# A change to a kernel

A Trainium2 kernel in raw Bass for eight cores. Each change is traced through the code before it is run; then its result is given, and at the end why.

## The inputs

The reference program's inputs, by name, type and shape, before any split over the cores:

~~~text
x: float32 [4, 512, 256]
ctx_1024: float32 [4, 1601, 256]
L0_attn_Wq: float32 [256, 256]
L0_attn_Wk: float32 [256, 256]
L0_attn_Wv: float32 [256, 256]
L0_attn_conv_q: float32 [256, 4]
L0_attn_conv_k: float32 [256, 4]
L0_attn_conv_v: float32 [256, 4]
L0_attn_Wb: float32 [256, 4]
L0_attn_fir_s: float32 [256, 3]
L0_attn_fir_m: float32 [256, 15]
L0_attn_fir_l: float32 [256, 64]
L0_attn_gW1: float32 [5376, 512]
L0_attn_gb1: float32 [512]
L0_attn_gW2: float32 [512, 20]
L0_attn_gb2: float32 [20]
L0_attn_log_tau: float32 [4]
L0_attn_eps_logit: float32 [4, 5]
L0_attn_norm_w: float32 [64]
L0_attn_Wo: float32 [256, 256]
L0_xattn_Wk: float32 [256, 256]
L0_xattn_Wv: float32 [256, 256]
L0_xattn_bv: float32 [256]
L0_xattn_Wq: float32 [256, 256]
L0_xattn_bq: float32 [256]
L0_xattn_Wo: float32 [256, 256]
L0_xattn_bo: float32 [256]
L0_ffn_w_gate: int32 [768, 256]
L0_ffn_w_up: int32 [768, 256]
L0_ffn_w_down: int32 [256, 768]
~~~

## The kernel

This version passes the check below. Parts that the changes do not touch are left out, as marked.

~~~python
from contextlib import ExitStack
import concourse.bass as bass
from concourse import mybir
F32 = mybir.dt.float32
I32 = mybir.dt.int32
ALU = mybir.AluOpType
ACT = mybir.ActivationFunctionType
AX = mybir.AxisListType
P = 128
CORES = 8
NB, L, D, H = 4, 512, 256, 4
DV = D // H
CT = D // P
W, Q = L, L // 2
OWN = W - Q
TW, TQ = W // P, Q // P
C = 64
G = P // C
C2, C4 = C // 2, C // 4
NQ = P // C2
TH = TW * H
STEPS = W // C
OWN_STEP = OWN // C
OWN_STEPS = STEPS - OWN_STEP
CONV_K = 4
FIRS = (3, 15, 64)
NF = len(FIRS)
FB = 8
BLK = Q // FB
WIN = 80
WPB = 4
NWIN = CT * BLK // WPB
NPATH = 5
DELTA, VALUE = 3, 4
NSTAT = 4
HF = 2 * D
HM = HF // P
ROWS = 8
W1_SLOTS = 2
W1_ADDS = 7
S_CTX = 1601
KV = [min(P, S_CTX - P * i) for i in range(-(-S_CTX // P))]
HID = 768
# ... lines 44 to 50 stand in the diff
FILL = {"statistics": 4, "turned statistics": 1, "mixture": 8, "x1": 2}
def sl(buf, p0, n, off, *dims):
    pitch = buf.ap[0][0]
    return bass.AP(buf.tensor, buf.offset + p0 * pitch + off, [[pitch, n]] + [[s, c] for s, c in dims])
# ... lines 55 to 58 left out
CONSTS = P + C + 5
CONV, GB1, GB2, TAU, EPS, NORM, BQ, BV = 0, 24, 28, 48, 52, 72, 73, 75
PARAMS = 77
def build(nc, a, out):
    with ExitStack() as ctx:
        arena = ctx.enter_context(nc.sbuf_tensor("arena", [P, WORDS], F32))
        psum = ctx.enter_context(nc.psum_tensor("psum", [P, 8, 512], F32))
# ... lines 66 to 75 left out
        def bank(i, p0, n, off, *dims):
            return sl(psv, p0, n, 512 * i + off, *dims)
        consts, expand, par = new(CONSTS), new(NPATH * P), new(PARAMS)
# ... lines 79 to 83 left out
        r2q, rq, eye2 = new(TQ * H), new(TQ * H), new(C)
        tau_t, tau_inv, eps_p, eps_keep = new(4 * H), new(H), new(H * NPATH), new(H)
        st = new(TQ * P)
        lg, pr, mx, sm, ms, rms = new(TQ * H * NPATH), new(TQ * H * NPATH), new(TQ * H), new(TQ * H), new(TQ * H), new(TQ * H)
# ... lines 88 to 91 left out
        bv_rep, w1_s = new(CT * P), new(HF)
        w1_part, w2_sb = new(NPATH * HF), new(HM * H * NPATH)
        PT, PH = H * NPATH * DV, NPATH * DV
        paths = new(TQ * PT)
        xT = new(CT * W)
        def path(t, first, count):
            tiles = range(TQ) if t is None else (t,)
            return sl(paths, 0, P, tiles[0] * PT + first * DV, (PH, len(tiles) * H), (DV, count), (1, DV))
# ... lines 100 to 106 stand in the diff
        PW = len(KV) * P
        p_sb, pT = new(TQ * PW, A), new(len(KV) * Q, A + TQ * PW)
        assert A + TQ * PW + len(KV) * Q <= top[0]
        B = top[0]
# ... lines 111 to 114 left out
        uw = new(TW * H * 2 * DV)
# ... lines 116 to 120 left out
        t32_sum, m1_next = (y_v[:, i * TH * C2:(i + 1) * TH * C2] for i in range(2))
# ... lines 122 to 124 left out
        hT = new(HM * Q, B + 3072)
# ... lines 126 to 131 left out
        w1_x, b_vo, bo_row = new(CT * HF), new(D), new(D)
# ... lines 133 to 142 left out
        warm, tap_diag = new(2 * P), new(CONV_K * P)
        warm_set, s_x = sem("warm_set"), [sem(f"x{c}_loaded") for c in range(CT)]
        s_wk, s_wv, s_wq = sem("wk_loaded"), sem("wv_loaded"), sem("wq_loaded")
        s_par, s_const, s_wb, s_expand = sem("params_loaded"), sem("consts_loaded"), sem("wbeta_loaded"), sem("expand_loaded")
        par_dve, par_act = sem("par_dve"), sem("par_act")
# ... lines 148 to 150 left out
        q_tap, q_conv, q_silu, q_squared, qss_mm, rq_step, rq_rooted = (
# ... lines 152 to 154 left out
        k_turned, k_kept, v_turned, v_own, kb_ready, vb_ready = (
# ... lines 156 to 158 left out
        fir_mm, fir_act, fir_dve, fir_sent = sem("fir_mm"), sem("fir_act"), sem("fir_dve"), sem("fir_sent")
        v_kept, v_conv_mm = sem("v_kept"), sem("v_conv_mm")
        made = sem("made")
        SCRATCH_SET, ZEROS_SET, ST_SET, DIAGS, EYE2_MADE = 1, 2, 3, 3 + CONV_K, 4 + CONV_K
# ... lines 163 to 166 left out
        m1n_mm, m1n_kept, m2n_mm, u_all_ready = sem("m1n_mm"), sem("m1n_kept"), sem("m2n_mm"), sem("u_all_ready")
        local_mm, loc_ready = sem("local_mm"), sem("loc_ready")
        uw_mm, uw_act, uw_dve = sem("uw_mm"), sem("uw_act"), sem("uw_dve")
        trans_mm, trans_ready, chain_mm, state_ready = sem("trans_mm"), sem("trans_ready"), sem("chain_mm"), sem("state_ready")
        q_less_mm, q_less_ready, o_local_mm, o_mm, o_ready = (
            sem("q_less_mm"), sem("q_less_ready"), sem("o_local_mm"), sem("o_mm"), sem("o_ready"))
        w1_in = [sem(f"w1_in{i}") for i in range(NPATH)]
        w1_add, w1x_in, w2_in, w1s_mm, w1s_ready = (
# ... lines 175 to 181 stand in the diff
            sem("mix_step"), sem("mixed"), sem("mix_sq"), sem("mix_ss"), sem("mix_root"), sem("mix_inv"), sem("mix_done"))
        on_mm, on_kept = sem("on_mm"), sem("on_kept")
        wo_in, wo_scaled, wo_mm, x_own_in = sem("wo_in"), sem("wo_scaled"), sem("wo_mm"), sem("x_own_in")
# ... lines 185 to 199 left out
        PGROUPS = [(4 * g, min(4, len(KV) - 4 * g)) for g in range(-(-len(KV) // 4))]
# ... lines 201 to 204 left out
        def p_views(n):
            t, g = divmod(n, NP)
            g0, count = PGROUPS[g]
# ... lines 208 to 214 left out
        def conv_y(n):
            proj, ct, size, _ = conv_parts(n)
            return (y_k, y_v, y_q)[proj][:, ct * size:(ct + 1) * size]
        def conv_dst(n):
            proj, ct, size, _ = conv_parts(n)
            return (kT, vT, qT)[proj][:, ct * size:(ct + 1) * size]
        def conv_w(n, k):
            proj, ct, _, _ = conv_parts(n)
# ... lines 223 to 230 left out
        def send_fir(queue, t):
            n = BLK // TQ
            for h in range(H):
                queue.dma_start(sl(paths, 0, P, t * PT + h * PH, (1, NF * DV)),
                                sl(fir, BLK * h + n * t, n, 0, (NF * DV, FB), (1, NF * DV))).then_inc(fir_sent, 16)
        def load_w1(queue, p):
# ... lines 237 to 263 stand in the diff
            load_w1(sp, 0)
            sp.dma_start(expand, a["expand"]).then_inc(s_expand, 16)
            load_w1(sp, 1)
            def load_taps(ct):
                n = P * FB * NF
                sp.dma_start(sl(taps, 0, WIN, ct * n, (1, n)), a["taps"][:, ct * n:(ct + 1) * n]).then_inc(taps_in, 16)
            load_taps(0)
            load_taps(1)
            sp.wait_ge(m2_mm, 1)
            sp.wait_ge(w1_add, W1_ADDS)
            load_w1(sp, 2)
            sp.wait_ge(w1_add, 2 * W1_ADDS)
# ... lines 276 to 278 left out
            sp.wait_ge(w1_add, 3 * W1_ADDS)
            load_w1(sp, 4)
            sp.wait_ge(fir_act, FGROUPS // 2)
# ... lines 282 to 349 left out
        def _(act):
# ... lines 351 to 354 left out
            def load_table(function):
                i = next(tables)
                act.activation(scratch[:, i:i + 1], scratch[:, 0:1], function)
# ... lines 358 to 380 left out
            act.activation(eps_p, par[:, EPS:EPS + H * NPATH], ACT.Tanh, scale=0.5).then_inc(par_act, 1)
            act.wait_ge(projected, 4)
            act.activation(conv_y(3), bank(PROJ_BANK[3], 0, P, 0, (1, W)), ACT.Copy).then_inc(v_kept, 1)
            def keep_win(w):
                ct, b = divmod(w, NWIN // CT)
                act.wait_ge(win_mm, w + 1)
                act.activation(sl(win, 0, WIN, ct * P * BLK + b * WPB, (BLK, P), (1, WPB)),
                               bank(WIN_BANK[w % 2], 0, WIN, 0, (1, P), (P, WPB)), ACT.Copy).then_inc(win_kept, 1)
            act.wait_ge(v_conv_mm, 1)
            act.activation(conv_dst(3), bank(PROJ_BANK[3], 0, P, 0, (1, W)), ACT.Silu).then_inc(silu_done, 1)
            for n in (4, 5):
                act.wait_ge(projected, n + 1)
                act.activation(conv_y(n), q_src(n, 0), ACT.Copy, scale=conv_w(n, CONV_K - 1)).then_inc(q_tap, 1)
            for i in range(2):
                act.wait_ge(k_turned, i + 1)
                act.activation(k_tok[:, i * 2 * D:(i + 1) * 2 * D], bank(4 + i, 0, P, 0, (1, 2 * D)), ACT.Copy).then_inc(k_kept, 1)
# ... lines 397 to 424 stand in the diff
            def keep_fir(u):
                act.wait_ge(fir_mm, u + 1)
                src, dst = fir_views(u)
# ... lines 428 to 461 stand in the diff
            act.activation(pr, lg, ACT.Exp).then_inc(exp_done, 1)
            load_table(ACT.Sqrt)
            for i, w in enumerate((w_qk, w_vo)):
                act.wait_ge(fold_mm, i + 1)
                act.activation(w, bank(6 + i, 0, P, 0, (1, 512)), ACT.Copy).then_inc(fold_kept, 1)
            act.wait_ge(fold_mm, 3)
            act.activation(bqk, bank(5, 0, P, 0, (1, CT)), ACT.Copy).then_inc(fold_kept, 1)
            def square_mix(t):
                act.wait_ge(mixed, t + 1)
                act.activation(sq_mix[:, t * D:(t + 1) * D], mix[:, t * D:(t + 1) * D], ACT.Square).then_inc(mix_sq, 1)
# ... lines 472 to 483 left out
            def keep_qk(t):
                act.wait_ge(qk_mm, t + 1)
                for ct in range(CT):
                    act.activation(qk[:, ct * Q + t * P:ct * Q + (t + 1) * P], bank(QK_BANK[t], 0, P, ct * P, (1, P)), ACT.Identity,
                                   bias=bqk[:, ct:ct + 1]).then_inc(qk_kept, 1)
# ... lines 489 to 537 left out
            for n in range(TQ * FT):
# ... lines 539 to 543 left out
                act.activation(sl(sg, 0, P, n % SG * P, (1, P)), bank(FFN_BANK[n], 0, P, 0, (1, P)), ACT.Silu).then_inc(silu_g, 1)
            load_table(ACT.Sqrt)
            for t in range(TQ):
                root_ln(2 * TQ + t)
        @block.tensor
        def _(pe):
# ... lines 550 to 555 stand in the diff
                proj, ct, size, before = conv_parts(n)
                pe.wait_ge((s_wk, s_wv, s_wq)[proj], 16)
# ... lines 558 to 619 left out
            def windows(count):
                for w in range(done_win[0], done_win[0] + count):
                    ct, b = divmod(w, NWIN // CT)
# ... lines 623 to 625 left out
                        pe.wait_ge(silu_done, 4)
                    if w >= 2:
# ... lines 628 to 633 stand in the diff
                    last.then_inc(win_mm, 1)
                done_win[0] += count
            done_fir = [0]
            HALF = FCH // 2
            def filters(halves):
                for i in range(done_fir[0], done_fir[0] + halves):
                    u, half = divmod(i, 2)
                    if i == 0:
                        pe.wait_ge(win_kept, NWIN)
# ... lines 643 to 650 stand in the diff
                            last = pe.matmul(bank(FIR_BANK[u], BLK * h, BLK, j * FB * NF, (1, FB * NF)),
                                             sl(win, 0, WIN, c * BLK, (1, BLK)), sl(taps, 0, WIN, c * FB * NF, (1, FB * NF)),
                                             start=True, stop=True, skip_group_check=True)
# ... lines 654 to 661 stand in the diff
                last = pe.matmul(bank(4, C2 * q, C2, th * C4, (1, C4)), sl(a32, C2 * q, C2, th * C2, (1, C2)),
                                 sl(u32, C2 * q, C2, th * C2 + C4, (1, C4)), start=True, stop=True, skip_group_check=True)
# ... lines 664 to 667 left out
            for i in range(TH * NQ):
                th, q = divmod(i, NQ)
                last = pe.matmul(bank(4, C2 * q, C2, (TH + th) * C4, (1, C4)), sl(t32, C2 * q, C4, th * C2, (1, C2)),
                                 sl(m1, C2 * q, C4, th * C4, (1, C4)), start=True, stop=True, skip_group_check=True)
            last.then_inc(m2_mm, 1)
# ... lines 673 to 678 stand in the diff
                th, g = divmod(i, G)
                last = pe.matmul(bank(6, C * g, C2, th * C2, (1, C2)), sl(a_next, C * g + C2, C2, th * C2, (1, C2)),
# ... lines 681 to 686 stand in the diff
                th, g = divmod(i, G)
                last = pe.matmul(bank(4, C * g, C2, th * C2, (1, C2)), sl(t32_sum, C * g, C2, th * C2, (1, C2)),
                                 sl(m1_next, C * g, C2, th * C2, (1, C2)), start=True, stop=True, skip_group_check=True)
            last.then_inc(m2n_mm, 1)
            turn(vT, (2, 3), 7, v_turned)
            windows(NWIN - done_win[0])
# ... lines 693 to 701 left out
            def local_products(parity):
                pe.wait_ge(q_silu, 1)
                pe.wait_ge(win_kept, NWIN)
                pe.wait_ge(local_mm, parity)
                for h in range(parity, H, 2):
                    ct, p0 = by_head_pair(h)
                    for t in range(TQ):
                        for g in range(G):
                            last = pe.matmul(bank(5, C * g, C, (parity * TQ * CT + t * CT + ct) * C, (1, C)),
                                             sl(kT, p0, DV, ct * W + (TW - TQ + t) * P + g * C, (1, C)),
                                             sl(qT, p0, DV, ct * Q + t * P + g * C, (1, C)), start=True, stop=True,
                                             skip_group_check=True)
                last.then_inc(local_mm, 1)
            def states_within(t):
                pe.wait_ge(vb_ready, t // 2 + 1)
# ... lines 717 to 721 left out
                if t == 2:
                    pe.wait_ge(rq_step, 1)
                if t == 3:
                    pe.wait_ge(v_own, 1)
                for h in range(H):
# ... lines 727 to 741 stand in the diff
            pe.wait_ge(uw_act, 2)
            pe.wait_ge(uw_dve, 2)
            for n in range(1, STEPS - 1):
                t, r0 = chunk(n)
                i, at = trans_at(n)
                for h in range(H):
                    ct, p0 = by_head_pair(h)
                    last = pe.matmul(bank(i, p0, DV, at + ct * DV, (1, DV)), sl(uw, r0, C, uw_of(t, h, 1), (1, DV)),
                                     sl(k_tok, r0, C, t * D + h * DV, (1, DV)), start=True, stop=True, skip_group_check=True)
            last.then_inc(trans_mm, 1)
            for n in range(STEPS - 1):
                t, r0 = chunk(n)
                i, at = state_bank(n)
# ... lines 755 to 763 stand in the diff
                t, r0 = chunk(n)
                for h in range(H):
                    ct, p0 = by_head_pair(h)
                    last = pe.matmul(bank(4 + n % G, p0, DV, own_columns(n) + ct * C, (1, C)), sl(uw, r0, C, uw_of(t, h, 1), (1, DV)),
                                     sl(al_loc, r0, C, ((t - TW + TQ) * H + h) * C, (1, C)), start=True, stop=True,
                                     skip_group_check=True)
                return last
            def outputs_local(n):
# ... lines 772 to 780 stand in the diff
                pe.wait_ge(state_ready, n)
# ... lines 782 to 788 stand in the diff
            def next_state(n):
                pe.wait_ge(state_ready, n)
                i, at = state_bank(n)
                for h in range(H):
                    ct, p0 = by_head_pair(h)
# ... lines 794 to 814 stand in the diff
                    m, k = divmod(i, CT)
                    if i == 0:
# ... lines 817 to 850 stand in the diff
            for t in range(TQ):
                last = pe.transpose(bank(7, 0, P, t * P, (1, P)), st[:, t * P:(t + 1) * P], ident)
            last.then_inc(st_mm, 1)
            keep_warm(6, FILL["turned statistics"])
# ... lines 855 to 867 stand in the diff
            pe.wait_ge(fold_in, 64)
            def fold(i, x, y):
                for m in range(CT):
                    for k in range(CT):
                        last = pe.matmul(bank(6 + i, 0, P, m * D, (1, D)), sl(x, 0, P, k * D + m * P, (1, P)),
                                         sl(y, 0, P, k * D, (1, D)), start=(k == 0), stop=(k == CT - 1),
                                         skip_group_check=True)
# ... lines 875 to 998 left out
        def _(dve):
# ... lines 1000 to 1079 left out
            def scale_v(i):
                dve.wait_ge(v_turned, i + 1)
                dve.tensor_tensor(sl(vk, 0, P, uw_of(2 * i, 0, 0), (2 * DV, 2 * H), (1, DV)), bank((2, 7)[i], 0, P, 0, (DV, 2 * H), (1, DV)),
                                  sl(s1, 0, P, 2 * i * H, (1, 2 * H), (0, DV)), ALU.mult).then_inc(vb_ready, 1)
            def conv_q(n):
                first = 3 * (CONV_K - 2) + (n - 2 * CT) * (CONV_K - 2)
                dve.wait_ge(q_tap, n - 2 * CT + 1)
                for k in range(1, CONV_K):
                    if k > 1:
                        dve.wait_ge(tap_step, first + k - 1)
                    dve.scalar_tensor_tensor(out=conv_y(n), in0=q_src(n, k), scalar=conv_w(n, CONV_K - 1 - k), in1=conv_y(n),
                                             op0=ALU.mult, op1=ALU.add).then_inc(tap_step if k < CONV_K - 1 else q_conv, 1)
            def mask_local():
                dve.wait_ge(local_mm, 2)
                n = TQ * CT
                dve.tensor_tensor(sl(al_loc, 0, P, 0, (C, 2), (2 * C, n), (1, C)), bank(5, 0, P, 0, (n * C, 2), (C, n), (1, C)),
                                  sl(consts, 0, P, M_INCL, (0, 2), (0, n), (1, C)), ALU.mult).then_inc(loc_ready, 1)
            dve.wait_ge(m1_mm, 1)
            dve.tensor_copy(m1, bank(4, 0, P, 0, (1, TH * C4))).then_inc(m1_kept, 1)
            dve.wait_ge(next_mm, 1)
# ... lines 1100 to 1121 stand in the diff
            dve.wait_ge(s_step, 4)
# ... lines 1123 to 1129 stand in the diff
            dve.wait_ge(rq_step, 1)
            dve.reciprocal(r2q, r2q).then_inc(rq_step, 1)
            def keep_uw(t):
                dve.wait_ge(uw_mm, UW_ORDER.index(t) + 1)
                dve.tensor_copy(uw[:, t * 512:(t + 1) * 512], bank(4 + t, 0, P, 0, (1, 512))).then_inc(uw_dve, 1)
            def keep_fir(u):
                dve.wait_ge(fir_mm, u + 1)
                src, dst = fir_views(u)
                dve.tensor_copy(dst, src).then_inc(fir_dve, 1)
            keep_uw(2)
            keep_fir(1)
# ... lines 1141 to 1217 stand in the diff
            def by_tile(x, n):
                return sl(x, 0, P, 0, (n, TQ), (1, n))
            def both(x, n, first=0):
                return sl(x, 0, P, first, (0, TQ), (1, n))
# ... lines 1222 to 1228 stand in the diff
            dve.wait_ge(gate_step, 2)
            dve.tensor_tensor(lg3, lg3, each(mx), ALU.subtract).then_inc(gate_step, 1)
            dve.wait_ge(gate_step, 3)
            dve.wait_ge(par_dve, 7)
            dve.tensor_tensor(sl(lg, 0, P, 0, (H * NPATH, TQ), (NPATH, H), (1, NPATH)),
                              sl(lg, 0, P, 0, (H * NPATH, TQ), (NPATH, H), (1, NPATH)),
                              sl(tau_inv, 0, P, 0, (0, TQ), (1, H), (0, NPATH)), ALU.mult).then_inc(gate_step, 1)
            dve.wait_ge(exp_done, 1)
            dve.tensor_reduce(sm, pr3, AX.X, ALU.add).then_inc(gate_step, 1)
# ... lines 1238 to 1240 left out
            dve.tensor_tensor(by_tile(mx, H), by_tile(mx, H), both(eps_keep, H), ALU.mult).then_inc(gate_step, 1)
            dve.wait_ge(gate_step, 7)
            dve.tensor_tensor(pr3, pr3, each(mx), ALU.mult).then_inc(gate_step, 1)
# ... lines 1244 to 1362 left out
    h, kind = row // 32, row // 8 % NSTAT
    expand = np.zeros((P, NPATH, P), np.float32)
# ... lines 1365 to 1412 left out
~~~

## The check

Each version is built for the chip and then run in the instruction-level simulator with its race detector on. The run must end, and the outputs must be finite and agree with the reference within bounds. A version can fail by a data race, a semaphore race, a deadlock, NaN or inf, wrong values, a read of memory that it has not written, or a refusal by the build. The simulator fills memory that was never written with NaN and refuses most reads of bytes that still belong to an earlier tile.

## Change 1, to the kernel above

~~~diff
--- before.py
+++ after.py
@@ -44,7 +44,8 @@
 FT = HID // P
 SG = 4
 L2_EPS, LN_EPS = 1e-6, 1e-5
-WARM = 5
+WARM = 6
+FILLED_WINDOWS = (2, 8, 12)
 WORDS = 53200
 FCH = 16
 FGROUPS = DV // FCH
@@ -100,7 +101,7 @@
         A = top[0]
         y_k, y_v, qT, y_q = new(CT * W), new(CT * W), new(CT * Q), new(CT * Q)
         kT, vT, k_tok, vk = new(CT * W), new(CT * W), new(CT * W), new(2 * CT * W)
-        sq_fir, sq_o, sq_v = y_k, vk[:, 0:512], vk[:, 512:1024]
+        sq_fir, sq_o, sq_v = y_k, vk[:, 0:512], y_v[:, 0:512]
         sq_fir = sl(y_k, 0, P, 0, (1, TQ * H * NF * DV))
         mix, sq_mix = kT[:, 0:512], kT[:, 512:1024]
         onT, statsT = vT[:, 0:CT * Q], vT[:, CT * Q:CT * Q + Q]
@@ -175,7 +176,7 @@
             sem("w1_add"), sem("w1x_in"), sem("w2_in"), sem("w1s_mm"), sem("w1s_ready"))
         sq_ready, stat_sum, sqrt_st, st_mm, statsT_ready = (
             sem("sq_ready"), sem("stat_sum"), sem("sqrt_st"), sem("st_mm"), sem("statsT_ready"))
-        SQ_V, SQ_FIR, SQ_O, ALL_SUMS = 1, 2, 3, 6 + 3 * TQ
+        SQ_V, SQ_FIR, SQ_O, ALL_SUMS = 1, 2, 2, 3 + 6 * TQ
         hid_mm, hid_act, lg_mm = sem("hid_mm"), sem("hid_act"), sem("lg_mm")
         gate_step, exp_done = sem("gate_step"), sem("exp_done")
         mix_step, mixed, mix_sq, mix_ss, mix_root, mix_inv, mix_done = (
@@ -237,27 +238,29 @@
             s = p % W1_SLOTS
             queue.dma_start(sl(w1_raw, 0, P, s * ROWS * HF, (1, ROWS * HF)),
                             dr(a["gW1"], (D + p * ROWS * P) * HF, (ROWS * HF, P), (1, ROWS * HF))).then_inc(w1_in[p], 16)
-        FIR_BANK, WIN_BANK = (3, 0, 1, 2), (5, 3)
+        FIR_BANK, WIN_BANK = (3, 0, 2, 3), (5, 3)
         def fir_views(u):
             return (bank(FIR_BANK[u], 0, P, 0, (1, FB), (FB, NF), (FB * NF, FCH)),
                     sl(fir, 0, P, u * FCH, (NF * DV, FB), (DV, NF), (1, FCH)))
         def state(n):
             return states[:, (n - 1) * CT * DV:n * CT * DV]
         def state_bank(n):
-            return 6 + n % G, n // G * CT * DV
+            return (6 + n % G, n // G * CT * DV) if n else (0, 0)
         def trans_at(n):
             return 4 + n % G, (n - 1) // 2 * CT * DV
         def uw_of(t, h, w):
             return t * H * 2 * DV + h * 2 * DV + w * DV
         UW_ORDER = (0, 2, 3, 1)
+        HID_BANK, W1S_BANK = (0, 4, 5, 1), 1
+        O_BANK = (4, 2)
         ON_BANK, WO_BANK, X1T_BANK, QK_BANK = (0, 4), (1, 5), (2, 6), (3, 7)
         FFN_BANK = (0, 1, 2, 4, 5, 6, 0, 1, 2, 3, 4, 5)
         block = ctx.enter_context(nc.Block())
         @block.sync
         def _(sp):
+            sp.dma_start(par, a["params"]).then_inc(s_par, 16)
             for ct in range(CT):
                 sp.dma_start(sl(xT, 0, P, ct * W, (1, W)), a["xT"][ct * P:(ct + 1) * P, :]).then_inc(s_x[ct], 16)
-            sp.dma_start(par, a["params"]).then_inc(s_par, 16)
             sp.dma_start(sl(w_beta, 0, P, 0, (H, CT), (1, H)),
                          a["Wb"].rearrange("(c p) n -> p c n", p=P)).then_inc(s_wb, 16)
             sp.dma_start(consts, a["consts"]).then_inc(s_const, 16)
@@ -397,28 +400,36 @@
             load_table(ACT.Sqrt)
             act.wait_ge(s_step, 2)
             act.activation(rn, r2, ACT.Sqrt).then_inc(rooted, 1)
-            for w in range(6):
+            for w in range(4):
                 keep_win(w)
+            load_table(ACT.Silu)
+            keep_win(4)
+            keep_win(5)
             act.wait_ge(m1n_mm, 1)
             act.activation(sl(m1_next, 2 * C2, C2, 0, (1, TH * C2)), bank(6, 2 * C2, C2, 0, (1, TH * C2)), ACT.Copy
                            ).then_inc(m1n_kept, 1)
             keep_win(6)
+            act.wait_ge(q_conv, 2)
+            act.activation(qT, y_q, ACT.Silu).then_inc(q_silu, 1)
             keep_win(7)
             act.wait_ge(made, ZEROS_SET)
             act.wait_ge(m2n_mm, 1)
             act.activation(sl(u_all, 2 * C2, C2, 3 * C2, (P, TH), (1, C2)), bank(4, 2 * C2, C2, 0, (C2, TH), (1, C2)), ACT.Copy
                            ).then_inc(u_all_ready, 1)
-            for w in range(8, 14):
-                keep_win(w)
-            load_table(ACT.Silu)
-            act.wait_ge(q_conv, 2)
-            act.activation(qT, y_q, ACT.Silu).then_inc(q_silu, 1)
-            for w in range(14, NWIN):
+            for w in range(8, NWIN):
                 keep_win(w)
             act.wait_ge(q_silu, 1)
             act.activation(y_q, qT, ACT.Square).then_inc(q_squared, 1)
             act.wait_ge(vb_ready, 2)
             act.activation(path(None, VALUE, 1), bank(7, 0, P, 0, (DV, TQ * H), (1, DV)), ACT.Copy).then_inc(v_own, 1)
+            act.wait_ge(v_own, 1)
+            act.activation(sq_v, path(None, VALUE, 1), ACT.Square).then_inc(sq_ready, 1)
+            load_table(ACT.Exp)
+            act.wait_ge(par_dve, 1)
+            act.activation(tau_t[:, H:2 * H], tau_t[:, 0:H], ACT.Exp, scale=-1.0).then_inc(par_act, 1)
+            act.wait_ge(par_act, 2)
+            act.activation(tau_t[:, 2 * H:3 * H], tau_t[:, H:2 * H], ACT.Ln, bias=1.0).then_inc(par_act, 1)
+            load_table(ACT.Sqrt)
             def keep_uw(t):
                 act.wait_ge(uw_mm, UW_ORDER.index(t) + 1)
                 act.activation(uw[:, t * 512:(t + 1) * 512], bank(4 + t, 0, P, 0, (1, 512)), ACT.Copy).then_inc(uw_act, 1)
@@ -428,34 +439,27 @@
                 act.activation(dst, src, ACT.Copy).then_inc(fir_act, 1)
             keep_fir(0)
             keep_uw(0)
+            act.wait_ge(rq_step, 2)
+            act.activation(rq, r2q, ACT.Sqrt).then_inc(rq_rooted, 1)
             keep_uw(3)
             keep_fir(2)
-            act.wait_ge(uw_mm, TW)
-            act.activation(sq_v, path(None, VALUE, 1), ACT.Square).then_inc(sq_ready, 1)
             act.wait_ge(fir_act, FGROUPS // 2)
             act.wait_ge(fir_dve, FGROUPS // 2)
             send_fir(act, 1)
-            load_table(ACT.Exp)
-            act.wait_ge(par_dve, 1)
-            act.activation(tau_t[:, H:2 * H], tau_t[:, 0:H], ACT.Exp, scale=-1.0).then_inc(par_act, 1)
-            act.wait_ge(par_act, 2)
-            act.activation(tau_t[:, 2 * H:3 * H], tau_t[:, H:2 * H], ACT.Ln, bias=1.0).then_inc(par_act, 1)
-            load_table(ACT.Sqrt)
-            act.wait_ge(rq_step, 2)
-            act.activation(rq, r2q, ACT.Sqrt).then_inc(rq_rooted, 1)
             act.wait_ge(fir_sent, 16 * TQ * H)
             act.activation(sq_fir, path(None, 0, NF), ACT.Square).then_inc(sq_ready, 1)
-            act.wait_ge(o_ready, 2)
-            act.activation(sq_o, path(None, DELTA, 1), ACT.Square).then_inc(sq_ready, 1)
+            for t in range(TQ):
+                act.wait_ge(o_ready, 2 * (t + 1))
+                act.activation(sq_o[:, t * D:(t + 1) * D], path(t, DELTA, 1), ACT.Square).then_inc(sq_ready, 1)
             act.wait_ge(w1s_mm, 1)
-            act.activation(w1_s, bank(3, 0, P, 0, (1, HF)), ACT.Copy).then_inc(w1s_ready, 1)
+            act.activation(w1_s, bank(W1S_BANK, 0, P, 0, (1, HF)), ACT.Copy).then_inc(w1s_ready, 1)
             act.wait_ge(stat_sum, ALL_SUMS)
             act.activation(sl(st, 0, P, 3, (32, TQ * H), (NSTAT, NPATH)), sl(st, 0, P, 1, (32, TQ * H), (NSTAT, NPATH)), ACT.Sqrt
                            ).then_inc(sqrt_st, 1)
             load_table(ACT.Gelu)
             for m in range(HM):
                 act.wait_ge(hid_mm, m + 1)
-                act.activation(hT[:, m * Q:(m + 1) * Q], bank(m, 0, P, 0, (1, Q)), ACT.Gelu, bias=par[:, GB1 + m:GB1 + m + 1]
+                act.activation(hT[:, m * Q:(m + 1) * Q], bank(HID_BANK[m], 0, P, 0, (1, Q)), ACT.Gelu, bias=par[:, GB1 + m:GB1 + m + 1]
                                ).then_inc(hid_act, 1)
             load_table(ACT.Exp)
             act.wait_ge(gate_step, 4)
@@ -550,6 +554,10 @@
             def keep_warm(into, times=1):
                 for _ in range(times):
                     pe.matmul(bank(into, 0, P, 0, (1, 2 * P)), warm[:, 0:P], warm, start=True, stop=True, skip_group_check=True)
+            def fill(into, times=1):
+                for _ in range(times):
+                    pe.matmul(bank(into, 0, P, 0, (1, 4 * P)), warm[:, 0:P], sl(warm, 0, P, 0, (0, 2), (1, 2 * P)), start=True,
+                              stop=True, skip_group_check=True)
             pe.wait_ge(warm_set, 1)
             keep_warm(5, WARM)
             def project(n):
@@ -628,6 +636,8 @@
                         pe.wait_ge(win_kept, w - 1)
                     if b == 0:
                         pe.wait_ge(silu_done, 3 + ct)
+                    if w in FILLED_WINDOWS:
+                        fill(WIN_BANK[w % 2])
                     for i in range(WPB):
                         first = OWN + FB * (b * WPB + i + 1) - WIN
                         last = pe.transpose(bank(WIN_BANK[w % 2], 0, WIN, i * P, (1, P)), sl(vT, 0, P, ct * W + first, (1, WIN)), ident)
@@ -643,8 +653,10 @@
                         pe.wait_ge(taps_in, 16 * CT)
                     if u == 1:
                         pe.wait_ge(q_conv, 2)
+                    if u == 2:
+                        pe.wait_ge(vb_ready, 1)
                     if u == 3:
-                        pe.wait_ge(vb_ready, 1)
+                        pe.wait_ge(fir_act, 1)
                     for j in range(half * HALF, (half + 1) * HALF):
                         for h in range(H):
                             c = h * DV + u * FCH + j
@@ -654,8 +666,24 @@
                     if half:
                         last.then_inc(fir_mm, 1)
                 done_fir[0] += halves
+            done_w1s = [0]
+            def sum_statistics(count):
+                for i in range(done_w1s[0], done_w1s[0] + count):
+                    p, half = divmod(i, 2)
+                    if i == 0:
+                        pe.wait_ge(s_expand, 16)
+                        pe.wait_ge(q_conv, 1)
+                    if half == 0:
+                        pe.wait_ge(w1_add, W1_ADDS * (p + 1))
+                    last = pe.matmul(bank(W1S_BANK, 0, P, half * D, (1, D)), sl(expand, 0, P, p * P, (1, P)),
+                                     sl(w1_part, 0, P, p * HF + half * D, (1, D)), start=(i == 0), stop=(p == NPATH - 1),
+                                     skip_group_check=True)
+                    if i == 2 * NPATH - 1:
+                        last.then_inc(w1s_mm, 1)
+                done_w1s[0] += count
             windows(2)
             pe.wait_ge(k_kept, 1)
+            fill(4, 2)
             pe.wait_ge(u32_ready, 1)
             for i in range(TH * NQ):
                 th, q = divmod(i, NQ)
@@ -673,6 +701,7 @@
             pe.wait_ge(t_lanes, 4)
             turn(vT, (0, 1), 2, v_turned)
             windows(2)
+            sum_statistics(2)
             pe.wait_ge(a_next_ready, 2)
             pe.wait_ge(u32_done, 1)
             for i in range(TH * G):
@@ -681,6 +710,7 @@
                                  sl(u32, C * g + C2, C2, th * C2, (1, C2)), start=True, stop=True, skip_group_check=True)
             last.then_inc(m1n_mm, 1)
             windows(2)
+            sum_statistics(2)
             pe.wait_ge(t32_done, 1)
             pe.wait_ge(m1n_kept, 2)
             for i in range(TH * G):
@@ -727,15 +757,20 @@
                     last = pe.matmul(bank(4 + t, 0, P, h * 2 * DV, (1, 2 * DV)), sl(u_all, 0, P, (t * H + h) * P, (1, P)),
                                      sl(vk, 0, P, uw_of(t, h, 0), (1, 2 * DV)), start=True, stop=True, skip_group_check=True)
                 last.then_inc(uw_mm, 1)
+            pe.wait_ge(q_conv, 2)
+            fill(0)
             filters(1)
             local_products(0)
             query_norms()
+            fill(0)
             filters(1)
             local_products(1)
             for t in UW_ORDER:
                 filters(1)
                 states_within(t)
             filters(2)
+            pe.wait_ge(fir_dve, 1)
+            fill(0)
             def chunk(n):
                 t, g = divmod(n, G)
                 return t, C * g
@@ -755,9 +790,10 @@
                 for h in range(H):
                     ct, p0 = by_head_pair(h)
                     last = pe.matmul(bank(i, p0, DV, at + ct * DV, (1, DV)), sl(k_tok, r0, C, t * D + h * DV, (1, DV)),
-                                     sl(uw, r0, C, uw_of(t, h, 0), (1, DV)), start=(n < G and ct == 0), stop=(n == 0),
+                                     sl(uw, r0, C, uw_of(t, h, 0), (1, DV)), start=(n <= G and ct == 0), stop=(n == 0),
                                      skip_group_check=True)
-            last.then_inc(chain_mm, 1)
+                if n in (0, STEPS - 2):
+                    last.then_inc(chain_mm, 1)
             def own_columns(n):
                 return (n - OWN_STEP) // G * CT * C
             def queries_less(n):
@@ -772,9 +808,9 @@
                 t, r0 = chunk(n)
                 for h in range(H):
                     ct, _ = by_head_pair(h)
-                    last = pe.matmul(bank(4 + h % 2, r0, C, 256 + own_columns(n) + ct * DV, (1, DV)),
+                    last = pe.matmul(bank(O_BANK[t - TW + TQ] + h % 2, r0, C, 256 + ct * DV, (1, DV)),
                                      sl(al_loc, r0, C, ((t - TW + TQ) * H + h) * C, (1, C)), sl(uw, r0, C, uw_of(t, h, 0), (1, DV)),
-                                     start=(n < OWN_STEP + G and ct == 0), stop=False, skip_group_check=True)
+                                     start=(ct == 0), stop=False, skip_group_check=True)
                 return last
             def outputs_state(n):
                 t, r0 = chunk(n)
@@ -782,7 +818,7 @@
                 pe.wait_ge(o_local_mm, 1)
                 for h in range(H):
                     ct, p0 = by_head_pair(h)
-                    last = pe.matmul(bank(4 + h % 2, r0, C, 256 + own_columns(n) + ct * DV, (1, DV)),
+                    last = pe.matmul(bank(O_BANK[t - TW + TQ] + h % 2, r0, C, 256 + ct * DV, (1, DV)),
                                      sl(qT, p0, DV, ct * Q + (n - OWN_STEP) * C, (1, C)), sl(state(n), p0, DV, ct * DV, (1, DV)),
                                      start=False, stop=True, skip_group_check=True)
                 last.then_inc(o_mm, 1)
@@ -794,21 +830,6 @@
                     last = pe.matmul(bank(i, p0, DV, at + ct * DV, (1, DV)), sl(m_t, p0, DV, ((n - 1) * CT + ct) * DV, (1, DV)),
                                      sl(state(n), p0, DV, ct * DV, (1, DV)), start=False, stop=True, skip_group_check=True)
                 last.then_inc(chain_mm, 1)
-            done_w1s = [0]
-            def sum_statistics(count):
-                for i in range(done_w1s[0], done_w1s[0] + count):
-                    p, half = divmod(i, 2)
-                    if i == 0:
-                        pe.wait_ge(s_expand, 16)
-                        pe.wait_ge(fir_act, 1)
-                    if half == 0:
-                        pe.wait_ge(w1_add, W1_ADDS * (p + 1))
-                    last = pe.matmul(bank(3, 0, P, half * D, (1, D)), sl(expand, 0, P, p * P, (1, P)),
-                                     sl(w1_part, 0, P, p * HF + half * D, (1, D)), start=(i == 0), stop=(p == NPATH - 1),
-                                     skip_group_check=True)
-                    if i == 2 * NPATH - 1:
-                        last.then_inc(w1s_mm, 1)
-                done_w1s[0] += count
             done_hid = [0]
             def hidden_tokens(count):
                 for i in range(done_hid[0], done_hid[0] + count):
@@ -817,34 +838,42 @@
                         pe.wait_ge(w1x_in, 16)
                         pe.wait_ge(fir_act, FGROUPS // 2)
                         pe.wait_ge(fir_dve, FGROUPS // 2)
+                    if m == 1:
+                        pe.wait_ge(o_ready, 2)
                     if m == HM - 1:
                         pe.wait_ge(w1s_ready, 1)
-                    pe.matmul(bank(m, 0, P, 0, (1, Q)), sl(w1_x, 0, P, k * HF + m * P, (1, P)), sl(xT, 0, P, k * W + OWN, (1, Q)),
+                    pe.matmul(bank(HID_BANK[m], 0, P, 0, (1, Q)), sl(w1_x, 0, P, k * HF + m * P, (1, P)), sl(xT, 0, P, k * W + OWN, (1, Q)),
                               start=(k == 0), stop=False, skip_group_check=True)
                 done_hid[0] += count
+            pe.wait_ge(trans_ready, 1)
+            pe.wait_ge(chain_mm, 2)
+            next_state(1)
+            queries_less(5)
+            queries_less(7)
             pe.wait_ge(trans_ready, 2)
-            next_state(1)
-            for n in (4, 6, 5, 7):
-                last = queries_less(n)
-            last.then_inc(q_less_mm, 1)
             next_state(2)
+            queries_less(4)
+            queries_less(6).then_inc(q_less_mm, 1)
+            next_state(3)
             sum_statistics(2)
-            next_state(3)
+            next_state(4)
+            pe.wait_ge(fir_act, FGROUPS // 2)
+            pe.wait_ge(fir_dve, FGROUPS // 2)
+            outputs_local(6)
+            outputs_local(7)
+            next_state(5)
             pe.wait_ge(q_less_ready, 2)
-            for n in (4, 6, 5, 7):
-                last = outputs_local(n)
-            last.then_inc(o_local_mm, 1)
-            next_state(4)
-            sum_statistics(2)
-            next_state(5)
+            outputs_local(4)
+            outputs_local(5).then_inc(o_local_mm, 1)
             outputs_state(4)
             outputs_state(5)
             next_state(6)
+            sum_statistics(2)
             outputs_state(6)
+            outputs_state(7)
+            hidden_tokens((HM - 1) * CT)
             sum_statistics(2)
-            outputs_state(7)
-            sum_statistics(4)
-            hidden_tokens(HM * CT)
+            hidden_tokens(CT)
             keep_warm(6, FILL["statistics"])
             pe.wait_ge(stat_sum, ALL_SUMS)
             pe.wait_ge(sqrt_st, 1)
@@ -855,13 +884,13 @@
             pe.wait_ge(statsT_ready, 1)
             pe.wait_ge(w1s_ready, 1)
             for m in range(HM):
-                pe.matmul(bank(m, 0, P, 0, (1, Q)), sl(w1_s, 0, P, m * P, (1, P)), statsT, start=False, stop=True,
+                pe.matmul(bank(HID_BANK[m], 0, P, 0, (1, Q)), sl(w1_s, 0, P, m * P, (1, P)), statsT, start=False, stop=True,
                           skip_group_check=True).then_inc(hid_mm, 1)
             pe.wait_ge(w2_in, 16)
             for m in range(HM):
                 pe.wait_ge(hid_act, m + 1)
                 for t in range(TQ):
-                    last = pe.matmul(bank(4, 0, P, t * H * NPATH, (1, H * NPATH)), hT[:, m * Q + t * P:m * Q + (t + 1) * P],
+                    last = pe.matmul(bank(2, 0, P, t * H * NPATH, (1, H * NPATH)), hT[:, m * Q + t * P:m * Q + (t + 1) * P],
                                      sl(w2_sb, 0, P, m * H * NPATH, (1, H * NPATH)), start=(m == 0 and t == 0),
                                      stop=(m == HM - 1), skip_group_check=True)
             last.then_inc(lg_mm, 1)
@@ -1100,22 +1129,20 @@
             join(1)
             join(3)
             conv_q(4)
-            conv_q(5)
             dve.wait_ge(m2_mm, 1)
             later = sl(u32, 0, P, C4, (C2, TH), (1, C4))
             dve.tensor_tensor(later, later, bank(4, 0, P, TH * C4, (C4, TH), (1, C4)), ALU.add).then_inc(u32_done, 1)
             dve.wait_ge(u32_done, 1)
             dve.transpose(t32_sum, u32).then_inc(t32_done, 1)
+            conv_q(5)
             def place(q):
                 dve.tensor_copy(sl(u_all, C2 * q, C2, C2 * q, (P, TH), (1, C2)), sl(u32, C2 * q, C2, 0, (C2, TH), (1, C2))
                                 ).then_inc(u_all_ready, 1)
+            dve.wait_ge(m1n_mm, 1)
+            dve.tensor_copy(sl(m1_next, 0, C2, 0, (1, TH * C2)), bank(6, 0, C2, 0, (1, TH * C2))).then_inc(m1n_kept, 1)
             dve.wait_ge(made, ZEROS_SET)
             place(0)
             place(1)
-            dve.wait_ge(m1n_mm, 1)
-            dve.tensor_copy(sl(m1_next, 0, C2, 0, (1, TH * C2)), bank(6, 0, C2, 0, (1, TH * C2))).then_inc(m1n_kept, 1)
-            place(2)
-            place(3)
             dve.wait_ge(rooted, 1)
             dve.wait_ge(beta_ready, 2)
             dve.tensor_tensor(s1, rn, beta, ALU.mult).then_inc(s_step, 1)
@@ -1123,7 +1150,35 @@
             dve.wait_ge(m2n_mm, 1)
             dve.tensor_copy(sl(u_all, 0, C2, C2, (P, TH), (1, C2)), bank(4, 0, C2, 0, (C2, TH), (1, C2))).then_inc(u_all_ready, 1)
             scale_v(0)
+            place(2)
+            place(3)
             scale_v(1)
+            def st_of(first, count, kind, t=None):
+                return sl(st, 0, P, (t or 0) * P + first * NSTAT + kind, (32, H if t is not None else TQ * H), (NSTAT, count))
+            def sums(first, count, t=None):
+                x = path(t, first, count)
+                dve.tensor_reduce(st_of(first, count, 0, t), x, AX.X, ALU.add).then_inc(stat_sum, 1)
+                dve.tensor_reduce(st_of(first, count, 2, t), x, AX.X, ALU.add, apply_absolute_value=True).then_inc(stat_sum, 1)
+            def fir_sum(t, absolute):
+                dve.wait_ge(fir_sent, 16 * TQ * H)
+                dve.tensor_reduce(st_of(0, NF, 2 if absolute else 0, t), path(t, 0, NF), AX.X, ALU.add,
+                                  apply_absolute_value=absolute).then_inc(stat_sum, 1)
+            def fir_squares(t):
+                dve.wait_ge(sq_ready, SQ_FIR)
+                n = H * NF * DV
+                dve.tensor_reduce(st_of(0, NF, 1, t), sl(y_k, 0, P, t * n, (NF * DV, H), (DV, NF), (1, DV)), AX.X, ALU.add
+                                  ).then_inc(stat_sum, 1)
+            dve.wait_ge(made, ST_SET)
+            dve.wait_ge(v_own, 1)
+            sums(VALUE, 1)
+            dve.wait_ge(sq_ready, SQ_V)
+            dve.tensor_reduce(st_of(VALUE, 1, 1), sl(sq_v, 0, P, 0, (DV, TQ * H), (DV, 1), (1, DV)), AX.X, ALU.add).then_inc(stat_sum, 1)
+            dve.wait_ge(par_act, 1)
+            dve.tensor_scalar(eps_p, eps_p, 0.1, 0.1, ALU.mult, ALU.add).then_inc(par_dve, 1)
+            dve.wait_ge(par_dve, 3)
+            dve.tensor_reduce(eps_keep, sl(eps_p, 0, P, 0, (NPATH, H), (1, NPATH)), AX.X, ALU.add).then_inc(par_dve, 1)
+            dve.wait_ge(par_dve, 4)
+            dve.tensor_scalar(eps_keep, eps_keep, -1.0, 1.0, ALU.mult, ALU.add).then_inc(par_dve, 1)
             dve.wait_ge(qss_mm, 1)
             dve.tensor_scalar(r2q, bank(6, 0, P, 0, (1, TQ * H)), L2_EPS, None, ALU.add).then_inc(rq_step, 1)
             mask_local()
@@ -1141,77 +1196,60 @@
             keep_uw(1)
             keep_fir(3)
             dve.wait_ge(made, EYE2_MADE)
-            dve.wait_ge(trans_mm, 1)
-            for n in (1, 2):
+            def keep_transitions(n):
                 i, _ = trans_at(n)
                 count = (STEPS - 2) // G * CT
                 dve.tensor_tensor(sl(m_t, 0, P, (n - 1) * CT * DV, (G * CT * DV, count // CT), (DV, CT), (1, DV)),
                                   bank(i, 0, P, 0, (CT * DV, count // CT), (DV, CT), (1, DV)),
                                   sl(eye2, 0, P, 0, (0, count // CT), (0, CT), (1, DV)), ALU.add).then_inc(trans_ready, 1)
             def keep_state(n):
-                dve.wait_ge(chain_mm, n)
+                dve.wait_ge(chain_mm, n + 1 if n > 1 else 1)
                 i, at = state_bank(n - 1)
                 dve.tensor_copy(state(n), bank(i, 0, P, at, (1, CT * DV))).then_inc(state_ready, 1)
+            def keep_outputs(t):
+                dve.wait_ge(o_mm, 2 * (t + 1))
+                for parity in range(2):
+                    dve.tensor_tensor(sl(paths, 0, P, t * PT + parity * PH + DELTA * DV, (2 * PH, CT), (1, DV)),
+                                      bank(O_BANK[t] + parity, 0, P, 256, (DV, CT), (1, DV)),
+                                      sl(rq, 0, P, t * H + parity, (2, CT), (0, DV)), ALU.mult).then_inc(o_ready, 1)
+            def delta_sums(t):
+                dve.wait_ge(o_ready, 2 * (t + 1))
+                sums(DELTA, 1, t)
+            def delta_squares(t):
+                dve.wait_ge(sq_ready, SQ_O + t + 1)
+                dve.tensor_reduce(st_of(DELTA, 1, 1, t), sl(sq_o, 0, P, t * D, (DV, H), (DV, 1), (1, DV)), AX.X, ALU.add
+                                  ).then_inc(stat_sum, 1)
+            dve.wait_ge(trans_mm, 1)
+            keep_transitions(1)
             keep_state(1)
-            def st_of(first, count, kind, t=None):
-                return sl(st, 0, P, (t or 0) * P + first * NSTAT + kind, (32, H if t is not None else TQ * H), (NSTAT, count))
-            def sums(first, count):
-                x = path(None, first, count)
-                dve.tensor_reduce(st_of(first, count, 0), x, AX.X, ALU.add).then_inc(stat_sum, 1)
-                dve.tensor_reduce(st_of(first, count, 2), x, AX.X, ALU.add, apply_absolute_value=True).then_inc(stat_sum, 1)
-            def fir_sum(t, absolute):
-                dve.wait_ge(fir_sent, 16 * TQ * H)
-                dve.tensor_reduce(st_of(0, NF, 2 if absolute else 0, t), path(t, 0, NF), AX.X, ALU.add,
-                                  apply_absolute_value=absolute).then_inc(stat_sum, 1)
-            def fir_squares(t):
-                dve.wait_ge(sq_ready, SQ_FIR)
-                n = H * NF * DV
-                dve.tensor_reduce(st_of(0, NF, 1, t), sl(y_k, 0, P, t * n, (NF * DV, H), (DV, NF), (1, DV)), AX.X, ALU.add
-                                  ).then_inc(stat_sum, 1)
-            def square_sums(first, count, squares, ready):
-                dve.wait_ge(sq_ready, ready)
-                dve.tensor_reduce(st_of(first, count, 1), squares, AX.X, ALU.add).then_inc(stat_sum, 1)
-            def by_groups(x, count):
-                return sl(x, 0, P, 0, (count * DV, TQ * H), (DV, count), (1, DV))
-            dve.wait_ge(made, ST_SET)
-            dve.wait_ge(v_own, 1)
-            sums(VALUE, 1)
-            square_sums(VALUE, 1, by_groups(sq_v, 1), SQ_V)
-            dve.wait_ge(par_act, 1)
-            dve.tensor_scalar(eps_p, eps_p, 0.1, 0.1, ALU.mult, ALU.add).then_inc(par_dve, 1)
-            dve.wait_ge(par_dve, 3)
-            dve.tensor_reduce(eps_keep, sl(eps_p, 0, P, 0, (NPATH, H), (1, NPATH)), AX.X, ALU.add).then_inc(par_dve, 1)
-            dve.wait_ge(par_dve, 4)
-            dve.tensor_scalar(eps_keep, eps_keep, -1.0, 1.0, ALU.mult, ALU.add).then_inc(par_dve, 1)
+            keep_transitions(2)
+            keep_state(2)
             dve.wait_ge(par_act, 3)
             dve.tensor_tensor(tau_pos, tau_pos, tau_ln, ALU.add).then_inc(par_dve, 1)
             dve.wait_ge(par_dve, 6)
             dve.reciprocal(tau_inv, tau_pos).then_inc(par_dve, 1)
-            keep_state(2)
+            keep_state(3)
             dve.wait_ge(q_less_mm, 1)
             for g in range(G):
                 q = sl(qT, 0, P, g * C, (P, TQ), (Q, CT), (1, C))
                 dve.tensor_tensor(q, q, bank(4 + g, 0, P, 0, (CT * C, TQ), (C, CT), (1, C)), ALU.add).then_inc(q_less_ready, 1)
-            keep_state(3)
             keep_state(4)
+            keep_state(5)
             fir_sum(0, False)
-            keep_state(5)
+            keep_state(6)
+            dve.wait_ge(rq_rooted, 1)
+            keep_outputs(0)
             fir_sum(0, True)
-            keep_state(6)
+            keep_state(7)
             fir_sum(1, False)
-            keep_state(7)
             fir_sum(1, True)
-            dve.wait_ge(o_mm, OWN_STEPS)
-            dve.wait_ge(rq_rooted, 1)
-            for parity in range(2):
-                dve.tensor_tensor(sl(paths, 0, P, parity * PH + DELTA * DV, (PT, TQ), (2 * PH, CT), (1, DV)),
-                                  bank(4 + parity, 0, P, 256, (CT * DV, TQ), (DV, CT), (1, DV)),
-                                  sl(rq, 0, P, parity, (H, TQ), (2, CT), (0, DV)), ALU.mult).then_inc(o_ready, 1)
+            delta_sums(0)
+            keep_outputs(1)
             fir_squares(0)
             fir_squares(1)
-            dve.wait_ge(o_ready, 2)
-            sums(DELTA, 1)
-            square_sums(DELTA, 1, by_groups(sq_o, 1), SQ_O)
+            delta_squares(0)
+            delta_sums(1)
+            delta_squares(1)
             dve.wait_ge(st_mm, 1)
             dve.tensor_copy(statsT, bank(7, 0, P, 0, (1, Q))).then_inc(statsT_ready, 1)
             lg3, pr3 = sl(lg, 0, P, 0, (NPATH, TQ * H), (1, NPATH)), sl(pr, 0, P, 0, (NPATH, TQ * H), (1, NPATH))
@@ -1222,7 +1260,7 @@
             def each(x):
                 return sl(x, 0, P, 0, (1, TQ * H), (0, NPATH))
             dve.wait_ge(lg_mm, 1)
-            dve.tensor_tensor(by_tile(lg, H * NPATH), bank(4, 0, P, 0, (H * NPATH, TQ), (1, H * NPATH)), both(par, H * NPATH, GB2),
+            dve.tensor_tensor(by_tile(lg, H * NPATH), bank(2, 0, P, 0, (H * NPATH, TQ), (1, H * NPATH)), both(par, H * NPATH, GB2),
                               ALU.add).then_inc(gate_step, 1)
             dve.wait_ge(gate_step, 1)
             dve.tensor_reduce(mx, lg3, AX.X, ALU.max).then_inc(gate_step, 1)
~~~

### Trace

**Step 1. Hunks in order.**
- WARM becomes 6. FILLED_WINDOWS is new.
- `sq_v` moves from `vk[:, 512:1024]` to `y_v[:, 0:512]`.
- SQ_O = 2 and ALL_SUMS = 3 + 6*TQ.
- FIR_BANK is (3,0,2,3). `state_bank(0)` is bank 0. HID_BANK, W1S_BANK and O_BANK are new.
- The params DMA goes first.
- ACT: Silu table and qT earlier; `sq_v`, Exp/Ln and `rq` earlier; `sq_o` per tile.
- PE: `fill`; `sum_statistics` moved earlier; chain, query, output and hidden orders; logits in bank 2.
- DVE: conv_q(5), place, value sums and eps moved; transitions split; outputs and delta sums per tile.

**Step 2. Counts.** `stat_sum`: the value gives 2 + 1 = 3, fir sums 4, fir squares 2, delta sums 4, delta squares 2. The total is 15, and 3 + 6*2 = 15. `sq_ready`, all from ACT: sq_v 1, sq_fir 2, sq_o 3 and 4. `delta_squares(t)` waits for `SQ_O + t + 1` = 3, 4. The `sum_statistics(2)` calls number five, so 10 = 2*NPATH. Load_table calls: three removed, three added.

**Step 3. sq_v's new bytes.** TH*C2 = 16*32 = 512, so `t32_sum` is exactly `y_v[:, 0:512]`. Its last reader is the m2n matmul group. ACT passes `act.wait_ge(m2n_mm, 1)` before it writes `sq_v`, so that is ordered.

`sq_fir` is `sl(y_k, 0, P, 0, (1, TQ*H*NF*DV))`, which is 1536 words from a buffer of 1024. It therefore runs 512 words on into `y_v`, which is `sq_v`. Can ACT's sq_fir land before DVE has reduced sq_v? ACT waits `fir_dve >= 2` first. The second `fir_dve` comes from DVE's keep_fir(3), queued after the sq_v reduce. The Trainium skill's VectorE page says the next op does not start until the pipe empties, and the queue is strict FIFO, so the reduce has finished. `m1_next` sits at 512:1024 and is not touched.

**Step 4. FIR banks.** u=2 in bank 2 waits `vb_ready` 1, after scale_v(0) has read bank 2. u=3 in bank 3 waits `fir_act` 1, and ACT's first fir is keep_fir(0), the reader of bank 3. u=1 in bank 0 waits q_conv 2. The two fill(0) calls precede halves 0 and 1, both u=0 in bank 3, so bank 0 holds no filter yet. The third follows `fir_dve` 1, when keep_fir(1) has read bank 0.

**Step 5. fill itself.** Output is 512 fp32, one bank; the moving operand `(0,2),(1,256)` is 512 elements of `warm`, which keep_warm already reads whole. Window fills at w = 2, 8, 12 go to bank 5 after `win_kept >= w-1`, so the earlier window is out. fill(4,2) follows `k_kept` 1, the reader of bank 4. Whether something unprinted still reads bank 4 before `u32_ready` is not shown.

**Step 6. Early statistics in bank 1.** The first call waits `q_conv` 1. Is bank 1 the bank of query projection 4, or of 5? PROJ_BANK is left out. The code guards bank 0 with q_conv 2 both at u=1 and before fill(0), which suits projection 5 in bank 0 and 4 in bank 1, but it is not proof. After this call nothing printed writes bank 1 until hidden m=3, which waits `w1s_ready`. Only i=0 carries start; i=1 overwrites cleared bits in columns 256 to 511, and later ones add. The GpSimd adds behind `w1_add` are left out; the sp loads 0 and 1 have no wait, and load 2 waits m2_mm, which precedes the first call.

**Step 7. Waits between ACT, PE and DVE.** ACT keeps windows 4 and 5 before m1n_kept; PE issues them before m1n_mm. Window 6 follows m1n_mm and comes before m2n, which needs both m1n_kept copies. DVE's m1n copy follows conv_q(5), whose `q_tap` 2 came long before from ACT. ACT's q_conv 2 after window 6 is thus already coming.

DVE's value block waits v_own and SQ_V. ACT needs windows 8 to 15 and vb_ready 2, which DVE has already given; PE's windows ask nothing later of DVE. ACT's `rq_step` 2 before keep_uw(3) needs mask_local, which needs `local_mm` 2, issued before the UW loop. par_dve before the moved ops stands at 2 by the existing wait for 3, and ACT asks only for 1. No cycle appears.

**Step 8. Chain.** n=0 writes bank 0; n=1 bank 7 column 0, n=2 bank 6 column 128, both with start at ct 0. n=3 (bank 7, 128), n=4 (bank 6, 256), n=5 (bank 7, 256) and n=6 (bank 6, 384) write without start on cleared bits. `chain_mm` is 1 after n=0 and 2 after n=6, then next_state(k) gives k + 2. keep_state(2) waits 3, keep_state(4) waits 5, keep_state(7) waits 8 = 2 + 6.

keep_state(1) reads bank 0 while PE writes 6 and 7. keep_transitions(1) reads bank 5 and fills m_t slots 0, 2, 4; next_state(1) uses slot 0 and waits trans_ready 1. Slot 1 follows trans_ready 2. queries_less(5), (7) use bank 5 after trans_ready 1; (4), (6) use bank 4 after 2. The increment on (6) covers all, since matmuls complete in order.

**Step 9. Outputs.** Tile 2 is in banks 4 and 5, tile 3 in 2 and 3, columns 256 to 383. outputs_local(6) waits `fir_act` 2 and `fir_dve` 2, so banks 2 and 3 are read out. Start at ct 0 clears quadrants 0 and 1 for n=6, 2 and 3 for n=7; ct 1 overwrites. outputs_local(4) follows `q_less_ready` 2. keep_outputs(0) waits `o_mm` 2 (n=4, 5) and reads banks 4 and 5 while PE is on 2, 3, 6, 0, 1. Hidden m=1 in bank 4 waits `o_ready` 2, which covers m=2 in bank 5 as well. keep_outputs(1) waits 4. DVE's keep_state(6) precedes it and needs only next_state(5), so neither side blocks.

**Step 10. Hidden and logits.** Bank 0 was read by keep_state(1), which PE's state_ready waits cover. HID_BANK is used alike in the three places: token products, statistics, Gelu. Bank 1's w1s copy on ACT needs `o_ready` 4, from outputs_state(7), issued earlier. Bank 2 logits follow `stat_sum` 15, hence keep_outputs(1). DVE reads bank 2 too. Later unprinted fills might name bank 2; the printed fold uses 6, 7 and 5.

**Step 11. u_all.** place(2) and place(3) now follow scale_v(0). They write rows 64 to 127, columns disjoint from ACT's 96 to 127 on rows 64 to 95. PE's wait on `u_all_ready` is in left-out lines; the total stays six.

**Step 12. Weighing.** No printed line yields a failure. The riskiest new access is sq_fir running over sq_v in `y_v`, closed by `act.wait_ge(fir_dve, FGROUPS // 2)`. What stays open is bank 1 against `q_conv` 1; if projection 5 were there, a PSUM race would come first. The forecast is a pass.

Verdict before the run: it passes the check (chance of passing: 71 in 100).

### Result

The version passed the check. It also gave the right result on a Trainium2 chip.

## Why change 1 passed

A near version failed with a data race:

~~~text
PsumBankConflict: PSUM bank conflict (core 0): PE WRITE(psum) and the earlier DVE READ(psum) both use PSUM bank 4, partitions 0-31, and nothing orders them: the earlier instruction is DVE instruction #97 and engine PE is only synchronized with DVE instructions through #96.
Prior Instruction I-1846 : DVE TensorTensor out=[dt.float32@arena_set+25946:[[53200, 128], [256, 3], [1, 128]]] in=[dt.float32@psum_set+2048:[[4096, 128], [1, 384]], dt.float32@arena_set+1034:[[53200, 128], [0, 3], [0, 2], [1, 64]]] op=AluOpType.add  update:S[trans_ready]++1
[cut]
~~~

From that version to this one (the hunks that bear on the fault; 7 others are left out):

~~~diff
--- before.py
+++ after.py
@@ -846,19 +849,21 @@
             pe.wait_ge(chain_mm, 2)
             next_state(1)
-            queries_less(4)
-            queries_less(6)
+            queries_less(5)
+            queries_less(7)
             pe.wait_ge(trans_ready, 2)
             next_state(2)
-            queries_less(5)
-            queries_less(7).then_inc(q_less_mm, 1)
+            queries_less(4)
+            queries_less(6).then_inc(q_less_mm, 1)
             next_state(3)
             sum_statistics(2)
             next_state(4)
+            pe.wait_ge(fir_act, FGROUPS // 2)
+            pe.wait_ge(fir_dve, FGROUPS // 2)
+            outputs_local(6)
+            outputs_local(7)
+            next_state(5)
             pe.wait_ge(q_less_ready, 2)
             outputs_local(4)
-            outputs_local(6)
-            next_state(5)
-            outputs_local(5)
-            outputs_local(7).then_inc(o_local_mm, 1)
+            outputs_local(5).then_inc(o_local_mm, 1)
             outputs_state(4)
             outputs_state(5)
~~~

The narrowest place is the query correction on PE. `keep_transitions(1)` reads bank 5 and `keep_transitions(2)` reads bank 4 (`trans_at`: 4 + n % G). `queries_less(n)` writes bank 4 + n % G. After `pe.wait_ge(trans_ready, 1)` only `next_state(1)`, `queries_less(5)` and `queries_less(7)` run, so the queries use bank 5. `queries_less(4)` and `(6)`, bank 4, stand behind `pe.wait_ge(trans_ready, 2)`, the increment on the second read.

The near version issued `queries_less(4)` and `(6)` before that second wait. Its message names the pair's read: `psum_set+2048` is 4 × 512, bank 4, 384 words, `update:S[trans_ready]++1`. That is `keep_transitions(2)`, DVE #97. PE was synchronized only through #96, likely `keep_state(1)`, which `next_state(1)` awaits with `state_ready` 1. Between `next_state(1)`, which writes bank 7, and the second wait, the only PE writes to bank 4 are `queries_less(4)` and `(6)`, so the write is theirs; each matmul there writes `DV` = 64 partitions, and the message names the quadrant 0-31.

The deciding rule is in the PSUM skill page: two engines on one bank and quadrant must be ordered by semaphore; the message applies it. In the kernel before the change, `trans_ready` 2 preceded all four calls.

The trace in hindsight. Step 8 decided it: "(4), (6) use bank 4 after 2". Step 3 says "the next op does not start until the pipe empties"; the VectorE page adds that a next op that is not held starts earlier. Its closing wait is right in the code: the second `fir_dve` comes from `keep_fir(3)`, later on the FIFO queue. The other recounts hold: `stat_sum` 15, `chain_mm` 8, six `u_all_ready` increments.

Step 12 ranked sq_fir over `y_v` as riskiest; the near run shows bank 4 broke first. Steps 5, 6, 10 and 11 left points on unprinted lines: bank 4 before `u32_ready`, PROJ_BANK and the `w1_add` adds, later fills, the `u_all_ready` wait. The pass settles these for the simulator; the chip gave the right result.

To carry over. When a change splits one wait on a PSUM evacuation into two, match each following matmul's bank, worked out from its index, with the count that the read of that same bank increments.
